# A change to a kernel

A Trainium2 kernel in raw Bass. Each change is traced through the code before it is run; then its result is given, and at the end why.

## The inputs

From the reference program:

~~~python
kernel_name = 'mk_gnn_preln_d4_gnn_r32_76f5c8'
~~~

The reference program's inputs, by name, type and shape:

~~~text
x: float32 [3125, 256]
src: int32 [53125]
dst: int32 [53125]
edge_attr_16: float32 [53125, 16]
node_vec1: float32 [3125, 1]
L0_gnn_W: float32 [256, 2]
L0_gnn_attn_l: float32 [2]
L0_gnn_attn_r: float32 [2]
L0_gnn_bias: float32 [2]
L1_gnn_weight: float32 [256, 256]
L1_gnn_bias: float32 [256]
L1_gnn_gamma: float32 [256]
L1_gnn_beta: float32 [256]
L1_gnn_running_mean: float32 [256]
L1_gnn_running_var: float32 [256]
L2_gnn_weight: float32 [256, 256]
L2_gnn_attn_l: float32 [4, 64]
L2_gnn_attn_r: float32 [4, 64]
L3_gnn_W_l: float32 [256, 256]
L3_gnn_b_l: float32 [256]
L3_gnn_W_r: float32 [256, 256]
L3_gnn_b_r: float32 [256]
L3_gnn_W_e: float32 [256, 16]
L3_gnn_att: float32 [4, 64]
L3_gnn_bias: float32 [256]
~~~

## The kernel

This version passes the check below. Parts that the changes do not touch are left out, as marked.

~~~python
from contextlib import ExitStack
import concourse.bass as bass
from concourse import mybir
F32 = mybir.dt.float32
BF16 = mybir.dt.bfloat16
I32 = mybir.dt.int32
ALU = mybir.AluOpType
ACT = mybir.ActivationFunctionType
X_AXIS = mybir.AxisListType.X
P = 128
NODES = 3125
EDGES = 53125
FEAT = 256
CHUNKS = FEAT // P
HEADS = 4
HEAD_DIM = FEAT // HEADS
# ... lines 17 to 22 left out
IPB = ITEMS // BLOCKS
# ... lines 24 to 26 left out
GCN_COLS = FEAT + EDGE_DIM
L2_COLS = FEAT + 2 * HEADS
L3_COLS = FEAT + HEADS
OUT_COLS = FEAT + 2 * HEADS
NEG_GAT, NEG_L2 = 0.2, 0.01
SLOTS = 44
G = 20
GROUPS = ITEMS // G
ROWS = HEADS * G
# ... lines 36 to 49 left out
def build(nc, io, out):
    ctx = ExitStack()
    def sb(name, shape, dt=F32):
        return ctx.enter_context(nc.sbuf_tensor(name, shape, dt))
    stage_sems = []
    def sem(name, kept=False):
        s = nc.alloc_semaphore(name=name)
        if not kept:
            stage_sems.append(s)
        return s
# ... lines 60 to 73 left out
        def mark(self, ins):
            self.n += 1
            ins.then_inc(self.sem, 1)
        def link(self, ins):
            self.mark(ins)
            self.eng.wait_ge(self.sem, self.n)
    idle = {e: sem(f"idle_{e}", kept=True) for e in ("act", "pool", "pe", "dve")}
    def hold(eng, who, s, value):
        eng.wait_ge(s, value)
        eng.sem_inc(idle[who], 1)
    with ctx:
        banks = ctx.enter_context(nc.psum_tensor("banks", [P, 8, 512], F32))
# ... lines 86 to 88 left out
        acc = sb("acc", [P, NODE_TILES, GCN_COLS])
        xr_parts = sb("xr_parts", [P, NODE_TILES, 3, L3_COLS], BF16)
        ident = sb("ident", [P, P])
# ... lines 92 to 100 left out
        tile_col = sb("tile_col", [P, ITEMS])
        src_idx = sb("src_idx", [P, ITEMS], I32)
        item_tile = sb("item_tile", [1, ITEMS], I32)
        off_col = sb("off_col", [P, ITEMS])
# ... lines 105 to 187 left out
        on = work[2][0:IPB, 1536:2048].rearrange("p (b e) -> p b e", b=BLOCKS)
# ... lines 189 to 193 left out
        with nc.Block() as block:
            @block.sync
            def _(sp):
                sp.dma_start(starts_i, io["tile_starts"].broadcast_to([NODE_TILES, EDGE_TILES])).then_inc(dst_loaded, 16)
# ... lines 198 to 212 left out
                sp.dma_start(tile_col[:], item_tile_d.unsqueeze(0).broadcast_to([P, ITEMS])).then_inc(tile_back, 16)
# ... lines 214 to 223 left out
            def _(pool):
# ... lines 225 to 227 left out
                pool.memset(ident[:], 0.0).then_inc(pool_chain_s, 1)
# ... lines 229 to 232 left out
                for b in range(BLOCKS):
                    rows = bass.IndirectOffsetOnAxis(ap=group_i[:, b:b + 1], axis=0)
                    pool.indirect_dma_start(dst_ext_i[:, b, :], None, io["dst_ext"], rows).then_inc(lists_in[b], 16)
                    pool.indirect_dma_start(src_i[:, b, :], None, io["src_tiles"], rows).then_inc(lists_in[b], 16)
            @block.vector
            def _(dve):
# ... lines 239 to 253 left out
                dve.sem_inc(counts_ready, 1)
# ... lines 255 to 261 left out
                dve.sem_inc(tile_ready, 1)
                c.link(dve.tensor_tensor(group_i[:], items_f[:], tile_of[:], ALU.subtract))
                dve.sem_inc(group_ready, 1)
# ... lines 265 to 289 left out
                dve.sem_inc(cols_ready, 1)
# ... lines 291 to 348 left out
        def norm_tiles(dve, s, updates, copy_cols, finish, later=()):
# ... lines 350 to 368 left out
            dve.sem_inc(s.out_free, 2)
# ... lines 370 to 374 left out
        def norm_rows(act, s, keep=None, later=()):
# ... lines 376 to 378 left out
            def rows(t, slot, rnd):
# ... lines 380 to 387 left out
        def project(pe, s, groups, keep=None):
            def turn(t, slot, rnd):
# ... lines 390 to 392 left out
                for k in range(CHUNKS):
                    rows = h_ring[:, slot, :] if keep is None else keep[:, t, :]
# ... lines 395 to 413 left out
        class Segments:
            def __init__(self, name):
                self.rows = sem(f"seg_rows_{name}")
# ... lines 417 to 422 left out
        def segment_max_pe(pe, s, values, heads, ready):
            pe.wait_ge(ready, 1)
            for hd in range(heads):
                for b in range(BLOCKS):
                    ins = pe.transpose(bank[hd][0:IPB, b * P:(b + 1) * P], values[:, b * IPB:(b + 1) * IPB, hd], ident[:])
                ins.then_inc(s.rows, 1)
            for way in range(2):
# ... lines 430 to 436 left out
                for hd in range(heads):
                    for b in range(BLOCKS):
                        g = hd * BLOCKS + b
                        at = b * IPB + way
# ... lines 441 to 448 left out
        def segment_max_dve(dve, c, s, result, heads):
# ... lines 450 to 461 left out
            dve.wait_ge(s.rows, heads)
# ... lines 463 to 470 left out
            dve.sem_inc(s.states, 1)
# ... lines 472 to 486 left out
            dve.sem_inc(s.states, 1)
# ... lines 488 to 490 left out
            dve.sem_inc(s.found, 1)
# ... lines 492 to 518 left out
        with nc.Block() as block:
            @block.sync
            def _(sp):
                sp.dma_start(wbuf[:, :, 0:2], io["l0_w"]).then_inc(l0_loads, 16)
                sp.dma_start(attn[:], io["l0_attn"].broadcast_to([P, 6])).then_inc(l0_loads, 16)
# ... lines 524 to 529 left out
                sp.dma_start(node_terms_d.unsqueeze(0), node_terms.rearrange("p k n -> p (k n)")).then_inc(a5_out, 16)
# ... lines 531 to 579 left out
            def _(dve):
# ... lines 581 to 586 left out
                dve.sem_inc(masks_ready, 1)
# ... lines 588 to 646 left out
        with nc.Block() as block:
            @block.scalar
            def _(act):
                def load_attrs(t, slot):
                    act.dma_start(attr_in[:, slot, :], io["attr_t"][:, bass.ds(t * SPLIT, SPLIT)]).then_inc(attr_loaded[slot], 16)
                def part(t, slot, rnd, k):
                    if k == 0:
# ... lines 654 to 656 left out
                        act.copy(attr_parts[:, slot, 0, :], attr_in[:, slot, :]).then_inc(part_ready, 1)
                    else:
                        act.wait_ge(rest_made, t * 2 + k)
                        act.copy(attr_parts[:, slot, k, :], attr_rest[:, slot, k - 1, :]).then_inc(part_ready, 1)
                def store_part(t, slot, k):
                    lo, hi = k * 3, min(k * 3 + 3, PAIRS)
                    act.wait_ge(part_ready, t * 3 + (k + 1))
                    act.dma_start(attr_parts_d[lo:hi, :, bass.ds(t * SPLIT, SPLIT)].rearrange("b p c -> p b c"),
                                  attr_parts[:, slot, k:k + 1, :].broadcast_to([P, hi - lo, SPLIT])).then_inc(parts_out[slot], 16)
# ... lines 666 to 760 left out
            def _(dve):
# ... lines 762 to 765 left out
                dve.sem_inc(er_rows_ready, 1)
# ... lines 767 to 772 left out
                dve.sem_inc(er_split, 1)
# ... lines 774 to 815 left out
        with nc.Block() as block:
# ... lines 817 to 824 left out
            def _(dve):
# ... lines 826 to 833 left out
                dve.sem_inc(masked0, 1)
# ... lines 835 to 855 left out
        with nc.Block() as block:
# ... lines 857 to 884 left out
            def _(act):
                act.sem_inc(sums_free0, 2)
# ... lines 887 to 919 left out
        with nc.Block() as block:
# ... lines 921 to 953 left out
            def _(dve):
# ... lines 955 to 963 left out
                dve.sem_inc(squares, 1)
# ... lines 965 to 971 left out
                dve.sem_inc(gates_in, 1)
# ... lines 973 to 1042 left out
        def accumulate(dve, cols, used, ready, done, extra=None, base=0, rounds=all_rounds, beside=None):
            dve.memset(acc[:], 0.0).then_inc(done, 1)
# ... lines 1045 to 1049 left out
            def one(rnd, begun, ended):
                t0 = rnd * RING
                tiles = item_tiles(dve, t0, RING)
                for u in range(RING):
# ... lines 1054 to 1059 left out
                    into = acc[:, bass.ds(tiles[u], 1), 0:cols].rearrange("p a f -> p (a f)")
                    dve.wait_ge(used, t + (base + 1))
                    dve.wait_ge(done, t + 1)
                    dve.tensor_tensor(into, into, bank[u % ACC_BANKS][:, 0:cols], ALU.add).then_inc(done, 1)
# ... lines 1064 to 1066 left out
        with nc.Block() as block:
# ... lines 1068 to 1079 left out
            def _(pe):
                pe.sem_inc(g1.rows_used, RING)
                def sums(t, u, rnd):
# ... lines 1083 to 1107 left out
        row_b = sb("row_b", [P, FEAT])
# ... lines 1109 to 1113 left out
        with nc.Block() as block:
            @block.sync
            def _(sp):
                for dst, name in ((wbuf[:, :, 0:FEAT], "l2_w"), (wt[0], "l2_wt"), (attn2[:], "l2_attn")):
                    sp.dma_start(dst, io[name]).then_inc(l2_loads, 16)
                sp.dma_start(row_b[:], io["l1_bias"].broadcast_to([P, FEAT])).then_inc(l2_loads, 16)
# ... lines 1120 to 1127 left out
            def _(pool):
                def add_self(t, slot, rnd):
                    rows = acc[:, bass.ds(t, 1), 0:FEAT].rearrange("p a f -> p (a f)")
# ... lines 1131 to 1134 left out
            def _(act):
                def keep(t, slot, rnd):
                    if t >= 2:
                        act.wait_ge(rows_out[slot], rnd * 32)
                    act.copy(row_ring[:, slot, :], bank[2 + slot][:, 0:L2_COLS]).then_inc(s2.out_free, 1)
# ... lines 1140 to 1153 left out
            def _(dve):
# ... lines 1155 to 1164 left out
                dve.sem_inc(heads_ready, 1)
# ... lines 1166 to 1171 left out
                def scale(t, slot, rnd):
                    rows = acc[:, bass.ds(t, 1), 0:FEAT].rearrange("p a f -> p (a f)")
# ... lines 1174 to 1176 left out
                def add(t, slot, rnd):
                    rows = acc[:, bass.ds(t, 1), 0:FEAT].rearrange("p a f -> p (a f)")
# ... lines 1179 to 1208 left out
        with nc.Block() as block:
            @block.sync
            def _(sp):
# ... lines 1212 to 1218 left out
                sp.dma_start(bias3[:, L3_COLS:L3_COLS + FEAT], io["l3_bias"][:, FEAT:2 * FEAT]).then_inc(l3_loads, 16)
                sp.dma_start(row_b[:], io["l3_att"].broadcast_to([P, FEAT])).then_inc(l3_loads, 16)
            @block.tensor
            def _(pe):
# ... lines 1223 to 1225 left out
                for n in range(2):
                    for k in range(CHUNKS):
                        for f in range(CHUNKS):
                            at = (n * CHUNKS + k) * HEADS
# ... lines 1230 to 1260 left out
            def _(dve):
# ... lines 1262 to 1270 left out
                dve.sem_inc(heads3_ready, 1)
                c.mark(dve.tensor_scalar(row_b[:], row_b[:], 1.0 - NEG_GAT, None, ALU.mult))
                dve.wait_ge(folded3, 1)
                for n in range(2):
                    at = n * CHUNKS * HEADS
# ... lines 1276 to 1278 left out
                    c.mark(dve.tensor_scalar(bias3[:, n * L3_COLS + FEAT:(n + 1) * L3_COLS],
                                             bank[7][0:1, n * HEADS:(n + 1) * HEADS], NEG_GAT, None, ALU.mult))
                c.link(dve.tensor_scalar(we_ext[:, FEAT:L3_COLS], bank[7][0:EDGE_DIM, 16:16 + HEADS], NEG_GAT, None, ALU.mult))
                dve.sem_inc(fold3_read, 1)
                dve.wait_ge(bias_spread, 1)
                for n in range(2):
                    c.mark(dve.tensor_copy(bias_rows[:, n, :], bank[4 + n][:, 0:L3_COLS]))
                for k in range(GROUPS2):
# ... lines 1287 to 1291 left out
                    c.link(dve.tensor_tensor(weights, side_logits[:, ts, 0:HEADS], acc[:, ts, FEAT + HEADS:L2_COLS], ALU.add))
                    c.link(dve.scalar_tensor_tensor(out=weights, in0=weights, scalar=NEG_L2, in1=weights, op0=ALU.mult, op1=ALU.max))
                    c.link(dve.tensor_reduce(small[0][:, ts], weights, X_AXIS, ALU.max))
                    dve.tensor_tensor(weights, weights, small[0][:, ts].unsqueeze(2).broadcast_to(by_head), ALU.subtract
                                      ).then_inc(less2, 1)
                    dve.wait_ge(exp2, k + 1)
                    c.link(dve.tensor_reduce(small[1][:, ts], weights, X_AXIS, ALU.add))
                    c.link(dve.reciprocal(small[1][:, ts], small[1][:, ts]))
                    c.link(dve.tensor_tensor(weights, weights, small[1][:, ts].unsqueeze(2).broadcast_to(by_head), ALU.mult))
                    rows = acc[:, ts, 0:FEAT].rearrange("p t (h d) -> p t h d", h=HEADS)
                    all_heads = [P, G2, HEADS, HEAD_DIM]
                    c.link(dve.tensor_tensor(rows, rows, weights.unsqueeze(3).broadcast_to(all_heads), ALU.mult))
                    c.link(dve.tensor_reduce(mean_head, acc[:, ts, 0:FEAT].rearrange("p t (h d) -> p t d h", h=HEADS), X_AXIS, ALU.add))
                    tile_x = x[:, ts, :].rearrange("p t (h d) -> p t h d", h=HEADS)
                    c.link(dve.tensor_tensor(tile_x, tile_x, mean_head.unsqueeze(2).broadcast_to(all_heads), ALU.add))
        s3 = Norm(3)
        xl_linear = sb("xl_linear", [P, NODE_TILES, HEADS])
        right_ring, rest_ring, last_ring = [
            item_vals[:, 0, k * 2 * L3_COLS:(k + 1) * 2 * L3_COLS].rearrange("p (s f) -> p s f", s=2) for k in range(3)]
# ... lines 1311 to 1318 left out
        item_pattern = hi_col[0:G, ROWS:2 * ROWS].bitcast(I32)
        with nc.Block() as block:
            @block.sync
            def _(sp):
                for t in range(0, NODE_TILES, 5):
                    sp.dma_start(x3_d[t * P:(t + 5) * P, :].rearrange("(t p) f -> p t f", p=P), x[:, t:t + 5, :]).then_inc(x3_out, 16)
                def store(t, slot, rnd):
# ... lines 1326 to 1328 left out
                    sp.dma_start(l3_table[bass.ds(t * P, P), FEAT:L3_COLS],
# ... lines 1330 to 1334 left out
            def _(act):
                def part(k):
                    def copy(t, slot, rnd):
                        act.wait_ge((right_ready, rest_ready, last_ready)[k], t + 1)
                        act.copy(xr_parts[:, t, k, :], (right_ring, rest_ring, last_ring)[k][:, slot, :]).then_inc(parts_made[k], 1)
                    return copy
                norm_rows(act, s3, later=[(LAG_OUT + k, part(k)) for k in range(3)])
            @block.tensor
            def _(pe):
                project(pe, s3, [(0, 0, L3_COLS), (1, L3_COLS, 2 * L3_COLS)])
            @block.gpsimd
            def _(pool):
                pool.iota(head_pattern, [[1, HEADS], [0, G]], base=0, channel_multiplier=0)
                pool.iota(item_pattern, [[0, HEADS], [1, G]], base=0, channel_multiplier=0)
# ... lines 1349 to 1356 left out
            def _(dve):
                def add_bias(t, slot, rnd):
# ... lines 1359 to 1361 left out
                    dve.tensor_tensor(right_ring[:, slot, :], right[:, 0:L3_COLS], bias_rows[:, 1, :], ALU.add).then_inc(right_ready, 1)
# ... lines 1363 to 1365 left out
                    dve.tensor_tensor(xl_linear[:, t, :], left[:, FEAT:L3_COLS], bias_rows[:, 0, FEAT:L3_COLS], ALU.add
# ... lines 1367 to 1376 left out
        own_logits = sb("own_logits", [P, NODE_TILES, HEADS])
        we_parts = sb("we_parts", [P, L3_COLS], BF16)
        we_part = flat(acc[:])[0:EDGE_DIM, 0:3 * L3_COLS // 2].bitcast(BF16).rearrange("p (k f) -> p k f", k=3)
        we_rest = flat(acc[:])[0:EDGE_DIM, 512:512 + 2 * L3_COLS].rearrange("p (k f) -> p k f", k=2)
        ident_b = sb("ident_b", [P, P], BF16)
        PAIR_STEPS = ITEMS // 2
        QUADS = ITEMS // 4
        GQ = G // 4
        GP = G // 2
        OWN_PAIRS = (NODE_TILES + 1) // 2
        slots = arena[:, :].rearrange("p (s f) -> p s f", s=SLOTS)
        xs = flat(x[:])
        soft = xs[:, 0:8 * L3_COLS].rearrange("p (s i f) -> p s i f", s=2, i=4)
        weighted = xs[:, 2080:2080 + 8 * OUT_COLS].rearrange("p (u f) -> p u f", u=8)
        own_soft = xs[:, 2080:2080 + 4 * L3_COLS].rearrange("p (s i f) -> p s i f", s=2, i=2)
# ... lines 1392 to 1398 stand in the diff
        diff = ws[0:ROWS, 3 * P:4 * P]
        edge_logits = ws[:, 512:512 + 2 * ROWS].rearrange("p (s h i) -> p s h i", s=2, h=HEADS)
        shares3 = ws[:, 672:672 + 2 * G * 2 * HEADS].rearrange("p (s i k) -> p s i k", s=2, k=2 * HEADS)
        attrs_turned = place_ring[:, :, 1, :].rearrange("p s (u e) -> p s u e", u=4)
# ... lines 1403 to 1408 left out
        item_rows3 = hi_col[0:G, 3 * ROWS:4 * ROWS]
        head_cols = sb("head_cols", [ROWS, HEADS])
        item_cols = hi_col[0:ROWS, 4 * ROWS:4 * ROWS + G]
        ends3 = sb("ends3", [ROWS, 2, HEADS])
        picked3 = sb("picked3", [ROWS, 2, G])
        carry3 = sb("carry3", [ROWS, 2])
        from_left = sb("from_left", [HEADS, 2, G + 1])
        from_right = sb("from_right", [HEADS, G + 1])
# ... lines 1417 to 1425 left out
        acc_zero = sem("acc_zero")
        rows3_in = [sem(f"rows3_in{u}") for u in range(SLOTS // 2)]
        attrs3_in = [sem(f"attrs3_in{u}") for u in range(8)]
        front_in = [sem(f"front_in{u}") for u in range(2)]
        back_in = [sem(f"back_in{u}") for u in range(2)]
        masks_in = [sem(f"masks_in{u}") for u in range(2)]
        far3 = sem("far3")
# ... lines 1433 to 1441 stand in the diff
        ends_spread = sem("ends_spread")
        states_ready = sem("states_ready")
        carried3 = sem("carried3")
        topped3 = sem("topped3")
# ... lines 1446 to 1458 left out
        added3 = sem("added3")
        own_turned = sem("own_turned")
        own_copied = sem("own_copied")
        own_summed = sem("own_summed")
# ... lines 1463 to 1468 stand in the diff
            return range(2 * o, min(2 * o + 2, NODE_TILES))
        def groups_at(s, offset):
            g, rest = divmod(s - offset, GP)
            return [g] if rest == 0 and 0 <= g < GROUPS else []
        def quads_at(s, offset):
            q, rest = divmod(s - offset, 2)
            return [q] if rest == 0 and 0 <= q < QUADS else []
        with nc.Block() as block:
            @block.gpsimd
# ... lines 1478 to 1484 stand in the diff
                                            bass.IndirectOffsetOnAxis(ap=src_idx[:, t:t + 1], axis=0)
                                            ).then_inc(rows3_in[t % (SLOTS // 2)], 16)
            @block.sync
            def _(sp):
                sp.dma_start(edge_tile, edge_tile_d.unsqueeze(0)).then_inc(edge_tile_in, 16)
                tiles = {}
                def load_attrs(t):
                    if t % 4 == 0:
                        tiles[t // 4] = item_tiles(sp, t, 4, edge_tile, EDGE_TILES - 1)
                    if t >= 8:
                        sp.wait_ge(summed3, (t - 8) // 2 + 1)
                    sp.dma_start(attrs_turned[:, t // 4 % 2, t % 4, :],
# ... lines 1497 to 1506 left out
                def load_masks(g):
                    if g >= 2:
                        sp.wait_ge(topped3, g - 1)
                    for hd in range(HEADS):
                        sp.dma_start(masks[hd * G:(hd + 1) * G, g % 2, :, :], masks_d[g * G:(g + 1) * G, :, :]).then_inc(masks_in[g % 2], 16)
# ... lines 1512 to 1517 left out
                for b in range(PAIRS):
                    sp.dma_start(we_parts[b * EDGE_DIM:(b + 1) * EDGE_DIM, :], we_part[:, b % 3, :]).then_inc(we_placed, 16)
                for t in range(2, 8):
                    load_attrs(t)
                with nc.allow_non_contiguous_dma(reason="small tables, once"):
                    sp.dma_start(mins, masks_d.rearrange("i k e -> i (k e)")[:, 3 * P - 1:3 * P + 1].unsqueeze(0).broadcast_to([HEADS, ITEMS, 2])
                                 ).then_inc(consts_in, 16)
                    sp.dma_start(first_loc[:], dst_rows_d.rearrange("(g x) -> x g", x=G * P)[0:1, :].broadcast_to([P, GROUPS])
                                 ).then_inc(consts_in, 16)
                    sp.dma_start(first_reset, masks_d.rearrange("(g i) k e -> (i k e) g", i=G)[0:1, :].broadcast_to([P, GROUPS])
# ... lines 1528 to 1531 left out
                for s in range(LAST_STEP + 1):
# ... lines 1533 to 1535 left out
                    for q in quads_at(s, -4):
                        if q >= 2:
                            load_front(q)
                    for q in quads_at(s, 13):
                        if q >= 2:
                            load_back(q)
                    for g in groups_at(s, -2):
# ... lines 1543 to 1545 left out
            def _(pe):
# ... lines 1547 to 1564 left out
                        ins = pe.matmul(bank[5][:, j * P:(j + 1) * P], terms[:, 1, q % 2, j * P:(j + 1) * P], a5[:], start=True, stop=True)
                    ins.then_inc(near3, 1)
                def sums(s):
                    q = s // 2
                    if s % 2 == 0:
# ... lines 1570 to 1576 stand in the diff
                        places = place_ring[:, q % 2, 0, t % 4 * P:(t % 4 + 1) * P]
                        for k in range(3):
# ... lines 1579 to 1587 stand in the diff
                    if o >= 1:
                        pe.wait_ge(own_copied, o)
                    for j, t in enumerate(own_tiles(o)):
                        ins = pe.transpose(bank[5][0:EDGE_DIM, j * P:(j + 1) * P], loop_attr[:, t, :], ident[:])
                    ins.then_inc(own_turned, 1)
                def own_sums(o):
                    pe.wait_ge(own_copied, o + 1)
                    if o >= 1:
                        pe.wait_ge(own_bent, o)
                    for j, t in enumerate(own_tiles(o)):
                        into = bank[6 + j][:, 0:L3_COLS]
                        for k in range(3):
                            pe.matmul(into, ident_b[:], xr_parts[:, t, k, :], start=(k == 0), stop=False)
                        pe.matmul(into, own_attr[:, o % 2, j * P:(j + 1) * P], we_ext[:], start=False, stop=False)
                        pe.matmul(bank[6 + j][:, 0:FEAT], ident[:], h[:, t, :], start=False, stop=False)
# ... lines 1603 to 1609 stand in the diff
                    if g >= 2:
                        pe.wait_ge(factored3, g - 1)
                    pe.transpose(bank[4][0:ROWS, 0:P], edge_logits[:, g % 2, :, :].rearrange("p h i -> p (h i)"), ident[:]).then_inc(logits_turned, 1)
                def spread_ends(g):
                    pe.wait_ge(ends_ready, g + 1)
                    for way in range(2):
                        ins = pe.matmul(bank[4][0:HEADS, P + way * G:P + (way + 1) * G], ends3[:, way, :], item_cols, start=True, stop=True)
                    ins.then_inc(ends_spread, 1)
                def carry(g):
                    pe.wait_ge(states_ready, g + 1)
                    pe.matmul(bank[4][0:ROWS, 168:168 + G], head_rows, from_left[:, g % 2, 0:G], start=True, stop=True)
                    pe.matmul(bank[4][0:ROWS, 168 + G:168 + 2 * G], head_rows, from_right[:, 1:G + 1], start=True, stop=True
                              ).then_inc(carried3, 1)
                def turn_back(g):
# ... lines 1624 to 1627 left out
                    pe.transpose(bank[4][:, 208:208 + ROWS], diff, ident[0:ROWS, 0:ROWS])
                    pe.transpose(bank[4][:, 288:288 + ROWS], tops, ident[0:ROWS, 0:ROWS]).then_inc(weights_in, 1)
# ... lines 1630 to 1638 left out
                pe.transpose(bank[4][0:ROWS, 0:HEADS], head_rows, ident[0:HEADS, 0:HEADS])
                pe.transpose(bank[4][0:ROWS, HEADS:HEADS + G], item_rows3, ident[0:G, 0:G]).then_inc(patterns_turned, 1)
                far(0)
                pe.wait_ge(we_placed, 16 * PAIRS)
                for s in range(LAST_STEP + 1):
                    if s < OWN_PAIRS:
                        own_turn(s)
                    if s < PAIR_STEPS:
                        sums(s)
                    if 1 <= s <= OWN_PAIRS:
                        own_sums(s - 1)
                    for q in quads_at(s, -1):
                        if q >= 1:
                            far(q)
                    for q in quads_at(s, 16):
                        near(q)
                    for q in quads_at(s, 18):
                        collect(4 * q)
                        collect(4 * q + 1)
                    for q in quads_at(s, 19):
                        collect(4 * q + 2)
                        collect(4 * q + 3)
                    for g in groups_at(s, 11):
                        turn(g)
                    for g in groups_at(s, 13):
                        spread_ends(g)
                    for g in groups_at(s, 14):
                        carry(g)
                    for g in groups_at(s, 16):
                        turn_back(g)
            @block.scalar
            def _(act):
                def place(q):
                    act.wait_ge(far3, q + 1)
                    if q >= 2:
                        act.wait_ge(summed3, 2 * q - 2)
                    act.activation(place_ring[:, q % 2, 0, :], bank[5][:, :], ACT.Relu, bias=ones[:, 0:1], scale=-1.0).then_inc(placed3, 1)
                def make_onehots(q):
                    act.wait_ge(near3, q + 1)
                    if q >= 2:
# ... lines 1679 to 1693 stand in the diff
                        act.wait_ge(own_summed, o - 1)
                    n = len(own_tiles(o)) * P
                    act.copy(own_attr[:, o % 2, 0:n], bank[5][0:EDGE_DIM, 0:n]).then_inc(own_copied, 1)
                def own_bend(o):
                    act.wait_ge(own_summed, o + 1)
# ... lines 1699 to 1705 stand in the diff
                        act.activation(factor[:], bank[4][:, 368:368 + HEADS], ACT.Exp, scale=first_place[:, g:g + 1]).then_inc(factored3, 1)
                    act.activation(shares3[:, g % 2, :, 0:HEADS].rearrange("p i h -> p h i"),
                                   bank[4][:, 208:208 + ROWS].rearrange("p (h i) -> p h i", h=HEADS), ACT.Exp).then_inc(exped3, 1)
                def beside(q):
                    g, k = divmod(q, GQ)
# ... lines 1711 to 1714 left out
                    act.copy(weighted[:, q % 2 * 4:q % 2 * 4 + 4, FEAT:OUT_COLS], shares3[:, g % 2, 4 * k:4 * k + 4, :]).then_inc(beside3, 1)
                place(0)
                for s in range(LAST_STEP + 1):
                    if s < PAIR_STEPS:
# ... lines 1719 to 1721 left out
                    for q in quads_at(s, -1):
# ... lines 1723 to 1726 left out
                    for q in quads_at(s, 16):
                        make_onehots(q)
                    for g in groups_at(s, 16):
                        weights(g)
                    for q in quads_at(s, 17):
                        beside(q)
            @block.vector
            def _(dve):
# ... lines 1735 to 1740 left out
                dve.sem_inc(we_split, 1)
                c.mark(dve.tensor_copy(ident_b[:], ident[:]))
# ... lines 1743 to 1745 left out
                c.link(dve.tensor_scalar(item_rows3, item_rows3, p_index[0:G, :], None, ALU.is_equal))
                dve.sem_inc(patterns_made, 1)
                dve.wait_ge(patterns_turned, 1)
                c.mark(dve.tensor_copy(head_cols[:], bank[4][0:ROWS, 0:HEADS]))
                c.mark(dve.tensor_copy(item_cols, bank[4][0:ROWS, HEADS:HEADS + G]))
                c.mark(dve.memset(from_left[:, 0, 0:1], -BIG))
                c.mark(dve.memset(from_right[:, G:G + 1], -BIG))
                dve.wait_ge(consts_in, 48)
                c.link(dve.tensor_scalar(first_place, first_loc[:], p_index[:], None, ALU.is_equal))
# ... lines 1755 to 1791 stand in the diff
                    dve.tensor_tensor_scan(run[:, 0:P], masks[:, g % 2, 0, :], bank[4][0:ROWS, 0:P], -BIG, ALU.add, ALU.max)
                    dve.tensor_tensor_scan(run[:, P:2 * P][:, ::-1], masks[:, g % 2, 1, ::-1], bank[4][0:ROWS, 0:P][:, ::-1], -BIG,
                                           ALU.add, ALU.max).then_inc(ran3, 1)
                    dve.wait_ge(ran3, g + 1)
                    dve.tensor_tensor(ends3[:], run[:, P - 1:P + 1].unsqueeze(2).broadcast_to([ROWS, 2, HEADS]),
                                      head_cols[:].unsqueeze(1).broadcast_to([ROWS, 2, HEADS]), ALU.mult).then_inc(ends_ready, 1)
                def states(g):
                    dve.wait_ge(ends_spread, g + 1)
                    begin = -BIG
                    if g >= 1:
                        begin = from_left[:, (g - 1) % 2, G:G + 1]
                        dve.wait_ge(states_ready, g)
                        dve.tensor_copy(from_left[:, g % 2, 0:1], begin)
                    items = slice(g * G, (g + 1) * G)
                    dve.tensor_tensor_scan(from_left[:, g % 2, 1:G + 1], mins[:, items, 0], bank[4][0:HEADS, P:P + G], begin, ALU.add, ALU.max)
                    dve.tensor_tensor_scan(from_right[:, 0:G][:, ::-1], mins[:, items, 1][:, ::-1], bank[4][0:HEADS, P + G:P + 2 * G][:, ::-1],
                                           -BIG, ALU.add, ALU.max).then_inc(states_ready, 1)
                def top(g):
# ... lines 1810 to 1813 left out
                    c.link(dve.tensor_tensor(picked3[:], bank[4][0:ROWS, 168:168 + 2 * G].rearrange("p (w i) -> p w i", w=2),
                                             item_cols.unsqueeze(1).broadcast_to([ROWS, 2, G]), ALU.mult))
                    c.link(dve.tensor_reduce(carry3[:], picked3[:], X_AXIS, ALU.add))
# ... lines 1817 to 1822 left out
                    if g >= 1:
# ... lines 1824 to 1826 left out
                        dve.tensor_scalar(falls[:], ident[0:HEADS, 0:HEADS], fall[:], None, ALU.mult).then_inc(falls_ready, 1)
                    dve.wait_ge(topped3, g + 1)
                    dve.tensor_tensor(diff, bank[4][0:ROWS, 0:P], tops, ALU.subtract).then_inc(diffed3, 1)
                def deposit(g):
                    dve.wait_ge(exped3, g + 1)
                    if g >= 2:
                        dve.wait_ge(beside3, GQ * (g - 1))
                    dve.tensor_tensor(shares3[:, g % 2, :, HEADS:2 * HEADS].rearrange("p i h -> p h i"),
                                      bank[4][:, 288:288 + ROWS].rearrange("p (h i) -> p h i", h=HEADS),
                                      last_col[:, g * G:(g + 1) * G].unsqueeze(1).broadcast_to([P, HEADS, G]), ALU.mult).then_inc(deposited3, 1)
                def rescale(g):
                    dve.wait_ge(factored3, g)
                    dve.wait_ge(added3, g * G)
                    if g * G // 4 not in tiles:
                        tiles[g * G // 4] = item_tiles(dve, g * G, 4)
                    at = bass.ds(tiles[g * G // 4][0], 1)
                    rows = acc[:, at, 0:FEAT].rearrange("p a (h d) -> p (a h) d", h=HEADS)
                    dve.tensor_tensor(rows, rows, factor[:].unsqueeze(2).broadcast_to([P, HEADS, HEAD_DIM]), ALU.mult)
                    sums = acc[:, at, FEAT:FEAT + HEADS].rearrange("p a h -> p (a h)")
                    dve.tensor_tensor(sums, sums, factor[:], ALU.mult).then_inc(rescaled3, 1)
                    dve.wait_ge(rescaled3, g)
                def weigh(q):
                    g, k = divmod(q, GQ)
# ... lines 1850 to 1852 left out
                    at = 4 * q % SLOTS
                    dve.tensor_tensor(weighted[:, q % 2 * 4:q % 2 * 4 + 4, 0:FEAT].rearrange("p i (h d) -> p i h d", h=HEADS),
                                      slots[:, at:at + 4, 0:FEAT].rearrange("p i (h d) -> p i h d", h=HEADS),
                                      shares3[:, g % 2, 4 * k:4 * k + 4, 0:HEADS].unsqueeze(3).broadcast_to([P, 4, HEADS, HEAD_DIM]),
                                      ALU.mult).then_inc(weighed3, 1)
                def add(t):
                    if t // 4 not in tiles:
                        tiles[t // 4] = item_tiles(dve, t, 4)
                    into = acc[:, bass.ds(tiles[t // 4][t % 4], 1), 0:OUT_COLS].rearrange("p a f -> p (a f)")
                    dve.wait_ge(collected3, t + 1)
                    if t >= 1:
                        dve.wait_ge(added3, t)
                    else:
# ... lines 1866 to 1872 stand in the diff
                    for q in quads_at(s, 19):
                        add(4 * q)
                        add(4 * q + 1)
# ... lines 1876 to 1886 stand in the diff
                    for g in groups_at(s, 13):
                        states(g)
                    for g in groups_at(s, 15):
                        top(g)
                    for g in groups_at(s, 17):
                        deposit(g)
                    for q in quads_at(s, 17):
                        weigh(q)
                    for g in groups_at(s, 18):
# ... lines 1896 to 1923 left out
        def head_scale(n, t):
            return share[n][:, t, :].unsqueeze(2).broadcast_to([P, HEADS, HEAD_DIM])
        with nc.Block() as block:
            @block.sync
            def _(sp):
                sp.dma_start(row_b[:], io["l3_bias"][:, 2 * FEAT:3 * FEAT].broadcast_to([P, FEAT])).then_inc(final_loads, 16)
# ... lines 1930 to 1939 left out
            def _(pool):
# ... lines 1941 to 1943 left out
                def add_bias(t, slot, rnd):
                    pool.wait_ge(own_weighed, t + 1)
                    pool.tensor_tensor(h[:, t, :], h[:, t, :], row_b[:], ALU.add).then_inc(own_biased, 1)
# ... lines 1947 to 1950 left out
            def _(act):
# ... lines 1952 to 1954 left out
                def norm(t, slot, rnd):
# ... lines 1956 to 1958 left out
                    act.activation(norm_ring[:, slot, :], x[:, t, :], ACT.Relu, bias=column(shift, t), scale=column(rstd, t)
                                   ).then_inc(normed, 1)
                def sigmoid(t, slot, rnd):
# ... lines 1962 to 1964 left out
                    act.activation(sig_ring[:, slot, :], acc[:, t, 0:FEAT], ACT.Sigmoid).then_inc(sigmoids, 1)
                pipelined(act, [(0, norm), (2, sigmoid)])
            @block.vector
            def _(dve):
                c = Chain(dve, "stage15_dve")
                edges_den = acc[:, :, FEAT:FEAT + HEADS]
                edges_top = acc[:, :, FEAT + HEADS:OUT_COLS]
                c.link(dve.tensor_scalar(den, edges_den, 0.0, -BIG, ALU.is_equal, ALU.mult))
                c.link(dve.tensor_tensor(den, den, edges_top, ALU.add))
                c.link(dve.tensor_tensor(top_all, den, own_logits[:], ALU.max))
                c.mark(dve.tensor_tensor(share[0], den, top_all, ALU.subtract))
                c.link(dve.tensor_tensor(share[1], own_logits[:], top_all, ALU.subtract))
                dve.sem_inc(shares_in, 1)
# ... lines 1978 to 1984 left out
                dve.sem_inc(shares, 1)
                def weigh(t, slot, rnd):
                    rows = heads_view(acc[:, t, 0:FEAT])
                    dve.tensor_tensor(rows, rows, head_scale(0, t), ALU.mult).then_inc(sum_weighed, 1)
                def add_own(t, slot, rnd):
                    dve.wait_ge(own_biased, t + 1)
                    dve.wait_ge(sum_weighed, t + 1)
                    dve.tensor_tensor(acc[:, t, 0:FEAT], acc[:, t, 0:FEAT], h[:, t, :], ALU.add).then_inc(biased, 1)
# ... lines 1993 to 1995 left out
                def times(t, slot, rnd):
                    dve.wait_ge(sigmoids, t + 1)
                    dve.tensor_tensor(sig_ring[:, slot, :], sig_ring[:, slot, :], acc[:, t, 0:FEAT], ALU.mult).then_inc(silu, 1)
# ... lines 1999 to 2009 left out
    before = np.full(1, -1, a["dst"].dtype)
# ... lines 2011 to 2060 left out
~~~

## The check

Each version is built for the chip and then run in the instruction-level simulator with its race detector on. The run must end, and the outputs must be finite and agree with the reference within bounds. A version can fail by a data race, a semaphore race, a deadlock, NaN or inf, wrong values, a read of memory that it has not written, or a refusal by the build. The simulator fills memory that was never written with NaN and refuses most reads of bytes that still belong to an earlier tile.

## Change 1, to the kernel above

~~~diff
--- before.py
+++ after.py
@@ -1392,7 +1392,6 @@
         own_attr = xs[0:EDGE_DIM, 3200:3712].rearrange("p (s e) -> p s e", s=2)
         masks = xs[0:ROWS, 4192:5216].rearrange("p (s k e) -> p s k e", s=2, k=4)
         terms = xs[0:TERMS, 5216:6240].bitcast(BF16).rearrange("p (w s e) -> p w s e", w=2, s=2)
-        att_cols = tile_col[:, 0:L3_COLS]
         ws = flat(wbuf[:])
         run = ws[0:ROWS, 0:2 * P]
         tops = ws[0:ROWS, 2 * P:3 * P]
@@ -1433,9 +1432,11 @@
         placed3 = sem("placed3")
         summed3 = sem("summed3")
         bent3 = sem("bent3")
+        gathered3 = sem("gathered3")
         scaled3 = sem("scaled3")
         reduced3 = sem("reduced3")
         masked3 = sem("masked3")
+        off3 = sem("off3")
         logits_turned = sem("logits_turned")
         ran3 = sem("ran3")
         ends_ready = sem("ends_ready")
@@ -1463,6 +1464,7 @@
         own_bent = sem("own_bent")
         own_scaled = sem("own_scaled")
         own_dotted = sem("own_dotted")
+        own_reduced = sem("own_reduced")
         LAST_STEP = 2 * (QUADS - 1) + 20
         pair_rows = attr_parts_d.rearrange("b p c -> (b p c)").rearrange("(k g e) -> k g e", g=EDGE_TILES, e=P)
         def own_tiles(o):
@@ -1478,7 +1480,7 @@
             def _(pool):
                 for t in range(ITEMS):
                     if t >= SLOTS // 2:
-                        pool.wait_ge(summed3, (t - SLOTS // 2) // 2 + 1)
+                        pool.wait_ge(gathered3, (t - SLOTS // 2) // 2 + 1)
                     if t >= SLOTS:
                         pool.wait_ge(weighed3, (t - SLOTS) // 4 + 1)
                     pool.indirect_dma_start(slots[:, t % SLOTS, :], None, l3_table,
@@ -1570,7 +1572,7 @@
                         tiles[q] = item_tiles(pe, 4 * q, 4)
                     pe.wait_ge(placed3, q + 1)
                     if s >= 2:
-                        pe.wait_ge(bent3, s - 1)
+                        pe.wait_ge(gathered3, s - 1)
                     for j in range(2):
                         t = 2 * s + j
                         into = bank[s % 2 * 2 + j][:, 0:L3_COLS]
@@ -1579,9 +1581,7 @@
                             pe.matmul(into, places, xr_parts[:, bass.ds(tiles[q][t % 4], 1), k, :].rearrange("p a f -> p (a f)"),
                                       start=(k == 0), stop=False)
                         pe.wait_ge(attrs3_in[t % 8], 16 * (t // 8 + 1))
-                        pe.matmul(into, attrs_turned[:, t // 4 % 2, t % 4, :], we_parts[:], start=False, stop=False)
-                        pe.wait_ge(rows3_in[t % (SLOTS // 2)], 16 * (t // (SLOTS // 2) + 1))
-                        ins = pe.matmul(into, ident[:], slots[:, t % SLOTS, :], start=False, stop=True)
+                        ins = pe.matmul(into, attrs_turned[:, t // 4 % 2, t % 4, :], we_parts[:], start=False, stop=True)
                     ins.then_inc(summed3, 1)
                 def own_turn(o):
                     pe.wait_ge(placed3, o // 2 + 1)
@@ -1603,7 +1603,7 @@
                         ins = pe.matmul(bank[6 + j][:, FEAT:L3_COLS], ident[:], xl_linear[:, t, :], start=False, stop=True)
                     ins.then_inc(own_summed, 1)
                 def turn(g):
-                    pe.wait_ge(masked3, g + 1)
+                    pe.wait_ge(off3, g + 1)
                     if g >= 1:
                         pe.wait_ge(exped3, g)
                         pe.wait_ge(deposited3, g)
@@ -1679,15 +1679,10 @@
                         act.wait_ge(collected3, 4 * q - 4)
                     act.activation(onehot[:, q % 2 * 4:q % 2 * 4 + 4, :].rearrange("p u n -> p (u n)"), bank[5][:, :], ACT.Relu,
                                    bias=ones[:, 0:1], scale=-1.0).then_inc(onehots3, 1)
-                def bend_pair(into, sums):
-                    into = into.rearrange("p i (h d) -> p i h d", h=HEADS)
-                    act.activation(into[:, :, :, 0:HEAD_DIM], sums[:, :, 0:FEAT].rearrange("p i (h d) -> p i h d", h=HEADS), ACT.Relu)
-                    return act.copy(into[:, :, :, HEAD_DIM], sums[:, :, FEAT:L3_COLS])
                 def bend(s):
-                    act.wait_ge(summed3, s + 1)
-                    if s >= 4:
-                        act.wait_ge(reduced3, s // 2 - 1)
-                    bend_pair(soft[:, s // 2 % 2, s % 2 * 2:s % 2 * 2 + 2, :], banks[:, s % 2 * 2:s % 2 * 2 + 2, :]).then_inc(bent3, 1)
+                    act.wait_ge(gathered3, s + 1)
+                    rows = soft[:, s // 2 % 2, s % 2 * 2:s % 2 * 2 + 2, 0:FEAT]
+                    act.activation(rows, rows, ACT.Relu).then_inc(bent3, 1)
                 def own_copy(o):
                     act.wait_ge(own_turned, o + 1)
                     if o >= 2:
@@ -1699,7 +1694,8 @@
                     if o >= 2:
                         act.wait_ge(own_dotted, o - 1)
                     n = len(own_tiles(o))
-                    bend_pair(own_soft[:, o % 2, 0:n, :], banks[:, 6:6 + n, :]).then_inc(own_bent, 1)
+                    act.activation(own_soft[:, o % 2, 0:n, 0:FEAT], banks[:, 6:6 + n, 0:FEAT], ACT.Relu)
+                    act.copy(own_soft[:, o % 2, 0:n, FEAT:L3_COLS], banks[:, 6:6 + n, FEAT:L3_COLS]).then_inc(own_bent, 1)
                 def weights(g):
                     act.wait_ge(weights_in, g + 1)
                     if g >= 1:
@@ -1755,37 +1751,50 @@
                 c.link(dve.scalar_tensor_tensor(out=first_place, in0=first_reset, scalar=0.0, in1=first_place,
                                                 op0=ALU.is_equal, op1=ALU.mult))
                 dve.wait_ge(we_placed, 16 * PAIRS)
-                c.mark(dve.memset(att_cols, 1.0))
-                c.link(dve.memset(acc[:], 0.0))
-                c.link(dve.tensor_copy(att_cols.rearrange("p (h d) -> p h d", h=HEADS)[:, :, 0:HEAD_DIM],
-                                       row_b[:].rearrange("p (h d) -> p h d", h=HEADS)))
-                dve.sem_inc(acc_zero, 1)
+                dve.memset(acc[:], 0.0).then_inc(acc_zero, 1)
                 tiles = {}
                 def by_att(rows, n):
-                    return dve.tensor_tensor(rows, rows, att_cols.unsqueeze(1).broadcast_to([P, n, L3_COLS]), ALU.mult)
+                    return dve.tensor_tensor(rows, rows, row_b[:].unsqueeze(1).broadcast_to([P, n, FEAT]), ALU.mult)
+                def gather_pair(s):
+                    dve.wait_ge(summed3, s + 1)
+                    for t in (2 * s, 2 * s + 1):
+                        dve.wait_ge(rows3_in[t % (SLOTS // 2)], 16 * (t // (SLOTS // 2) + 1))
+                    at = 2 * s % SLOTS
+                    if s >= 4:
+                        dve.wait_ge(masked3, s // 2 - 1)
+                    dve.tensor_tensor(soft[:, s // 2 % 2, s % 2 * 2:s % 2 * 2 + 2, :], banks[:, s % 2 * 2:s % 2 * 2 + 2, 0:L3_COLS],
+                                      slots[:, at:at + 2, :], ALU.add).then_inc(gathered3, 1)
                 def scale_soft(q):
                     dve.wait_ge(bent3, 2 * q + 2)
-                    by_att(soft[:, q % 2, :, :], 4).then_inc(scaled3, 1)
+                    by_att(soft[:, q % 2, :, 0:FEAT], 4).then_inc(scaled3, 1)
                 def reduce_soft(q):
                     g, k = divmod(q, GQ)
                     if g >= 2:
                         dve.wait_ge(logits_turned, g - 1)
                     dve.wait_ge(scaled3, q + 1)
                     dve.tensor_reduce(edge_logits[:, g % 2, :, 4 * k:4 * k + 4].rearrange("p h i -> p i h"),
-                                      soft[:, q % 2, :, :].rearrange("p i (h d) -> p i h d", h=HEADS), X_AXIS, ALU.add).then_inc(reduced3, 1)
+                                      soft[:, q % 2, :, 0:FEAT].rearrange("p i (h d) -> p i h d", h=HEADS), X_AXIS, ALU.add).then_inc(reduced3, 1)
                 def own_scale(o):
                     dve.wait_ge(own_bent, o + 1)
                     n = len(own_tiles(o))
-                    by_att(own_soft[:, o % 2, 0:n, :], n).then_inc(own_scaled, 1)
+                    by_att(own_soft[:, o % 2, 0:n, 0:FEAT], n).then_inc(own_scaled, 1)
                 def own_dot(o):
                     dve.wait_ge(own_scaled, o + 1)
                     n = len(own_tiles(o))
-                    dve.tensor_reduce(own_logits[:, 2 * o:2 * o + n, :], own_soft[:, o % 2, 0:n, :].rearrange("p i (h d) -> p i h d", h=HEADS),
-                                      X_AXIS, ALU.add).then_inc(own_dotted, 1)
+                    dve.tensor_reduce(own_logits[:, 2 * o:2 * o + n, :], own_soft[:, o % 2, 0:n, 0:FEAT].rearrange("p i (h d) -> p i h d", h=HEADS),
+                                      X_AXIS, ALU.add).then_inc(own_reduced, 1)
+                    dve.wait_ge(own_reduced, o + 1)
+                    dve.tensor_tensor(own_logits[:, 2 * o:2 * o + n, :], own_logits[:, 2 * o:2 * o + n, :], own_soft[:, o % 2, 0:n, FEAT:L3_COLS],
+                                      ALU.add).then_inc(own_dotted, 1)
+                def add_linear(q):
+                    g, k = divmod(q, GQ)
+                    dve.wait_ge(reduced3, q + 1)
+                    quad = edge_logits[:, g % 2, :, 4 * k:4 * k + 4].rearrange("p h i -> p i h")
+                    dve.tensor_tensor(quad, quad, soft[:, q % 2, :, FEAT:L3_COLS], ALU.add).then_inc(masked3, 1)
                 def mask(g):
-                    dve.wait_ge(reduced3, GQ * (g + 1))
+                    dve.wait_ge(masked3, GQ * (g + 1))
                     dve.tensor_tensor(edge_logits[:, g % 2, :, :], edge_logits[:, g % 2, :, :],
-                                      off_col[:, g * G:(g + 1) * G].unsqueeze(1).broadcast_to([P, HEADS, G]), ALU.add).then_inc(masked3, 1)
+                                      off_col[:, g * G:(g + 1) * G].unsqueeze(1).broadcast_to([P, HEADS, G]), ALU.add).then_inc(off3, 1)
                 def scans(g):
                     dve.wait_ge(logits_turned, g + 1)
                     dve.wait_ge(masks_in[g % 2], 64 * (g // 2 + 1))
@@ -1866,7 +1875,9 @@
                         dve.wait_ge(acc_zero, 1)
                     dve.tensor_tensor(into, into, bank[6 + t % 2][:, 0:OUT_COLS], ALU.add).then_inc(added3, 1)
                 for s in range(LAST_STEP + 1):
-                    for q in quads_at(s, 2):
+                    if s < PAIR_STEPS:
+                        gather_pair(s)
+                    for q in quads_at(s, 3):
                         scale_soft(q)
                     if 2 <= s < OWN_PAIRS + 2:
                         own_scale(s - 2)
@@ -1876,11 +1887,13 @@
                     for q in quads_at(s, 20):
                         add(4 * q + 2)
                         add(4 * q + 3)
-                    for q in quads_at(s, 2):
+                    for q in quads_at(s, 3):
                         reduce_soft(q)
                     if 2 <= s < OWN_PAIRS + 2:
                         own_dot(s - 2)
-                    for g in groups_at(s, 10):
+                    for q in quads_at(s, 3):
+                        add_linear(q)
+                    for g in groups_at(s, 11):
                         mask(g)
                     for g in groups_at(s, 12):
                         scans(g)
~~~

### Trace

**Step 1. The hunks in order.**
1. `att_cols` (a view of `tile_col`) goes.
2. New semaphores `gathered3`, `off3`.
3. New semaphore `own_reduced`.
4. Pool row gathers wait on `gathered3` instead of `summed3`.
5. PE `sums` waits on `gathered3` instead of `bent3` for banks 0-3.
6. PE drops the identity matmul of `slots` and its `rows3_in` wait. The attribute matmul takes `stop=True`.
7. `turn` waits on `off3` instead of `masked3`.
8. `bend` becomes an in-place Relu on `soft[..., 0:FEAT]`, after `gathered3`.
9. `own_bend` writes `own_soft` in plain column order.
10. DVE setup: `att_cols` fills go, and the `acc` memset increments `acc_zero` itself.
11. New DVE functions `gather_pair` and `add_linear`. `own_dot` gains an add, and `mask` signals `off3`.
12. DVE schedule: gather at s, quads at offset 3, mask at offset 11.

**Step 2. Is the arithmetic the same?** Before, each head had 65 columns: 64 Relu values times attention, plus one linear value times 1.0. Now `tensor_reduce` sums 64 columns per head from `0:FEAT`, and `add_linear` adds `soft[:, q % 2, :, FEAT:L3_COLS]`. The source row that left PSUM returns through `slots[:, at:at + 2, :]` in all 260 columns, before the Relu. The own path still puts `h` and `xl_linear` in by matmul, so it needs no gather. The value is the same up to fp32 rounding.

**Step 3. Who writes the attention factor?** `by_att` now reads `row_b`, `[P, 256]`. It was loaded from `l3_att` and scaled by `1.0 - NEG_GAT` in an earlier block. The old code copied `row_b` at this same place, so it held the factor there. The next printed load of `row_b` is in the following block. Broadcast to `[P, n, 256]` it matches `soft[:, q % 2, :, 0:FEAT]` (n = 4) and the own slice. Closed.

**Step 4. `acc` memset.** `we_part` and `we_rest` lie in `acc`. `dve.wait_ge(we_placed, 16 * PAIRS)` precedes the memset, so the DMA reads have landed, and the earlier chain was linked. `add(0)` waits `acc_zero` 1, now attached to the memset. Dropping the `c.link` calls leaves the chain count consistent, since only `mark` raises `n`.

**Step 5. PSUM banks 0-3.** s=0 writes banks 0,1 and s=1 banks 2,3. s=2 waits `gathered3` 1, so gather 0 has read 0,1. s=100 waits 99, hence gather 98 is done, the last user of banks 0,1. DVE reads a pair only after `dve.wait_ge(summed3, s + 1)`. The Trainium skill (PSUM) makes any two engines in one bank and quadrant a collision. PE fills the other pair meanwhile, so none occurs. Each group opens with `start=(k == 0)` and is alone in its bank. `gather_pair` has one PSUM input and one SBUF input, as that page allows.

**Step 6. Row DMAs.** s=0 waits `rows3_in[0]` and `[1]` at 16. s=11 (t=22,23) waits 32 on the same two. Pool's t=22 waits `gathered3` 1 and t=23 also 1: (23-22)//2+1. So no second increment can arrive before DVE has passed its first wait. Slots: t=44 waits `gathered3` 12 and `weighed3` 1, covering both readers of slot 0. `at = 2 * s % SLOTS` is even, at most 42, so `at + 2` stays within 44.

Can this lock? Gather s needs row 2s+1, which needs weigh of quad (2s-43)//4, issued at DVE step at most s-4.5. s=22: t=45 needs weigh(0), step 17. It is ahead in the queue. Closed.

**Step 7. The `soft` ring.** Quad q uses slot q % 2.
- s=4 and s=5 (quad 2) wait `masked3` 1. `add_linear(0)` is issued at step 3, before step 4.
- s=100 (quad 50) waits 49, supplied by `add_linear(48)` at step 99.

`add_linear` itself waits `reduced3`, reduce waits `scaled3`, and scale waits `bent3` 2q+2. The old readers and the old ACT writer are therefore finished. `bend(s)` waits `gathered3` s+1 before reading and writing in place. DVE reads of columns 256-259 come after `bent3`, which follows `gathered3`, so the same-engine read after write has a wait. That matters because the Trainium skill (VectorE) denies that the drain alone covers it.

**Step 8. `edge_logits`.** `reduce_soft(q)` writes `[P,4,4]`, and `add_linear(q)` waits `reduced3` q+1 and updates in place. With GQ=5, group 0's last quad is 4, step 11. `mask(0)` stands later in step 11 and waits `masked3` 5. Group g: quad 5g+4 at 10g+11, mask at 10g+11. PE's `turn(g)` at 10g+11 waits `off3` g+1, and `scans` at 10g+12 waits `logits_turned`. Reuse by group g+2 is held by `logits_turned` g+1. Both semaphores have one incrementing site each in the printed lines. Shapes of `quad` and `soft[..., 256:260]` are both `[P,4 items,4 heads]`.

**Step 9. Does DVE, now waiting on PE at every step, close a cycle?** DVE step s opens on PE `sums(s)`, which follows all of PE step s-1. Those older PE parts need, among others:
- `spread_ends(g)` at 13: DVE `scans` at 12;
- `carry` at 14: `states` at 13;
- `turn_back` at 16: `top` at 15;
- `collect(4q)` at 18: `weigh` at 17.

Each of these DVE producers lies in an earlier step. `turn(g)` at 11 needs `mask` of step 11, and DVE enters that step on `sums(10g+11)`, which PE issues before `turn`. `sums(s)` needs `gathered3` s-1, from DVE step s-2, and `placed3`. Inside PE's own steps the far blocks trigger `place`; its printed waits are `far3` and `summed3` 2q-2, both earlier PE work. The ACT call of `bend` lies in lines 1719-1721, left out. Under `if s < PAIR_STEPS` it can need gather s, which comes first in DVE step s, while scale of quad q waits until 2q+3 for bend 2q+1. No printed cycle.

**Step 10. Own path.** `own_bend` issues a Relu without an increment and then a copy with `own_bent`. Could PE overwrite bank 6 under the Relu? The Trainium skill calls ScalarE's queue strict FIFO, and the removed `bend_pair` also signalled on its second instruction. That old shape does not close the question by itself, but a ScalarE instruction finishing behind the later copy would contradict the FIFO.

`own_dot`: reduce raises `own_reduced` to o+1, DVE waits that, adds columns 256-259, then raises `own_dotted`. `own_bend(o)` waits o-1, so `own_soft` is reused only after the add. `own_dot(12)` falls at step 14 (25 tiles, 13 pairs). `weigh(0)`, which overlays that memory, is at step 17, behind its wait on `exped3` 1, which follows `diffed3` 1 from `top(0)` at step 15. `own_logits` is next printed in a later block.

**Step 11. The tail and the build.** `gather_pair` stops with `PAIR_STEPS`, equal to 2·QUADS. The last `add_linear` is at 2(QUADS-1)+3, below `LAST_STEP`. No SBUF is added. Three semaphores join. The full count needs left-out lines; the printed per-stage families are 22, 8 and 6. All new SBUF operands start at partition 0, so no quadrant mismatch arises.

**Step 12. Weighing.** No fault was found. The riskiest new access is `gather_pair` overwriting a `soft` slot, closed by `dve.wait_ge(masked3, s // 2 - 1)` with `add_linear` one step earlier in the queue. Next comes the reuse of `rows3_in`, closed by Pool's wait on `gathered3`. What remains uncertain is the left-out ACT call order and any unseen use of the renamed signals. The forecast is a pass.

Verdict before the run: it passes the check (chance of passing: 88 in 100).

### Result

The version passed the check. It also gave the right result on a Trainium2 chip.

## Why change 1 passed

A near version failed with a semaphore race:

~~~text
SemaphoreRace: DVE (I-30926) waits for semaphore $149 rows3_in0 >= 16, which can be met by Pool (I-7359) (incremented it to 16) and also by Pool (I-7426) (incremented it to 32): on hardware the wait may pass after either.
~~~

From that version to this one:

~~~diff
--- before.py
+++ after.py
@@ -1481,5 +1481,5 @@
                 for t in range(ITEMS):
                     if t >= SLOTS // 2:
-                        pool.wait_ge(summed3, (t - SLOTS // 2) // 2 + 1)
+                        pool.wait_ge(gathered3, (t - SLOTS // 2) // 2 + 1)
                     if t >= SLOTS:
                         pool.wait_ge(weighed3, (t - SLOTS) // 4 + 1)
~~~

Moving the row add from PE to `gather_pair` also moves the reader of `rows3_in`. The 22 semaphores are reused: t=0 and t=22 both raise `rows3_in[0]`, to 16 and then 32. Pool must therefore not issue t=22 until DVE has passed its wait for 16, or until the increment to 16 has been made.

`pool.wait_ge(gathered3, (t - SLOTS // 2) // 2 + 1)` ensures that. For t=22 it asks for 1, which only `gather_pair(0)` supplies, after its waits on `rows3_in[0]` and `rows3_in[1]`.

The near version kept `summed3` there. In the kernel before the change that was sound, because PE itself waited on `rows3_in` before the matmul that raised `summed3`. With that PE wait deleted, `summed3` 1 says nothing about DVE or about the increment to 16. The message shows the result: the DVE wait on `rows3_in0 >= 16` (likely in `gather_pair(0)`) can be met by Pool's increment to 16 or to 32 (likely t=0 and t=22).

The deciding rule is the message's: a wait must not be satisfiable by an increment that it does not count and that is ordered neither after the wait nor after the increments that it counts. The Trainium skill on DMA gives the reason on silicon: two DMAs in flight on one semaphore can fill the count before the first has landed. The near version on a chip: not run.

The trace in hindsight. Step 6 decided it: it recounted t=22 and t=23 as both waiting for `gathered3` 1 and closed the reuse of `rows3_in` with Pool's wait. Step 12 ranked that second, behind the `soft` slot, yet it is the place the near version broke.

Step 9 rested on a left-out line for the ACT call of `bend`, and step 11 on a partial semaphore count. The passed check settles both for this version. Step 10 drew completion order from the skill's words on strict FIFO, which is an inference. The simulator pass does not settle it for the chip, and the one correct chip result agrees with it without proving it.

To carry over. When a change moves the consumer of DMA-filled slots to another engine, check that the issuer's throttle counts a signal raised after the new consumer's wait on each reused DMA semaphore, or after the increments which that wait counts, and not merely the old consumer's signal.
